# A change to a kernel

A Trainium2 kernel in raw Bass. Each change is traced through the code before it is run; then its result is given, and at the end why.

## The inputs

From the reference program:

~~~python
kernel_name = 'mk_perceiver_d4_seqx_r4_e7b688'
~~~

The reference program's inputs, by name, type and shape:

~~~text
x: float32 [32, 32, 256]
ctx_1024: float32 [32, 257, 256]
mask_BxS2_ff1: float32 [32, 257]
L0_xattn_wq: float32 [256, 256]
L0_xattn_wk: float32 [256, 256]
L0_xattn_wv: float32 [256, 256]
L0_xattn_ln_gamma: float32 [256]
L0_xattn_ln_beta: float32 [256]
L0_xattn_dense_w: float32 [256, 256]
L0_xattn_dense_b: float32 [256]
L0_attn_W_Q: float32 [256, 256]
L0_attn_W_K: float32 [256, 256]
L0_attn_W_V: float32 [256, 256]
L0_attn_W_O: float32 [256, 256]
L0_ffn_scale: float32 [256]
L0_ffn_centroids: float32 [8, 256]
L0_ffn_up_w: float32 [8, 256, 1024]
L0_ffn_down_w: float32 [8, 512, 256]
L1_xattn_ln_g: float32 [256]
L1_xattn_ln_b: float32 [256]
L1_xattn_cln_g: float32 [256]
L1_xattn_cln_b: float32 [256]
L1_xattn_Wq: float32 [256, 1024]
L1_xattn_Wkv: float32 [256, 128]
L1_xattn_Wo: float32 [1024, 256]
L1_xattn_Wff1: float32 [256, 2048]
L1_xattn_Wff2: float32 [1024, 256]
L1_attn_W_attn: float32 [1536, 256]
L1_attn_W_proj: float32 [256, 1024]
L1_ffn_gate_w: float32 [8, 256]
L1_ffn_gate_b: float32 [8]
L1_ffn_w1: float32 [8, 256, 1024]
L1_ffn_b1: float32 [8, 1024]
L1_ffn_w3: float32 [8, 256, 1024]
L1_ffn_b3: float32 [8, 1024]
L1_ffn_w2: float32 [8, 512, 256]
L1_ffn_b2: float32 [8, 256]
L1_ffn_sw1: float32 [256, 1024]
L1_ffn_sb1: float32 [1024]
L1_ffn_sw3: float32 [256, 1024]
L1_ffn_sb3: float32 [1024]
L1_ffn_sw2: float32 [512, 256]
L1_ffn_sb2: float32 [256]
L2_xattn_Wq: float32 [256, 256]
L2_xattn_bq: float32 [256]
L2_xattn_Wk: float32 [256, 256]
L2_xattn_bk: float32 [256]
L2_xattn_Wv: float32 [256, 256]
L2_xattn_bv: float32 [256]
L2_xattn_Wo: float32 [256, 256]
L2_xattn_bo: float32 [256]
L2_attn_w_q: float32 [256, 256]
L2_attn_w_k: float32 [256, 64]
L2_attn_w_v: float32 [256, 64]
L2_attn_w_o: float32 [256, 256]
L2_ffn_gate_w: float32 [8, 256]
L2_ffn_expert_w: float32 [8, 256, 256]
L3_xattn_Wq: float32 [256, 512]
L3_xattn_Wkv: float32 [256, 1024]
L3_xattn_Wout: float32 [512, 256]
L3_xattn_gm: float32 [256]
L3_xattn_bm: float32 [256]
L3_xattn_gl: float32 [256]
L3_xattn_bl: float32 [256]
L3_attn_Wq: float32 [256, 256]
L3_attn_Wk: float32 [256, 256]
L3_attn_Wv: float32 [256, 256]
L3_attn_gq: float32 [16]
L3_attn_gk: float32 [16]
L3_attn_Wo: float32 [256, 256]
L3_attn_bo: float32 [256]
L3_attn_ln_w: float32 [256]
L3_attn_ln_b: float32 [256]
L3_ffn_Wg: float32 [256, 6]
L3_ffn_bg: float32 [6]
L3_ffn_W1: float32 [6, 256, 512]
L3_ffn_b1: float32 [6, 512]
L3_ffn_W2: float32 [6, 512, 256]
L3_ffn_b2: float32 [6, 256]
~~~

## The kernel

This version passes the check below. Parts that the changes do not touch are left out, as marked.

~~~python
from contextlib import ExitStack
import concourse.bass as bass
import numpy as np
from concourse import mybir
F32 = mybir.dt.float32
ALU = mybir.AluOpType
ACT = mybir.ActivationFunctionType
AX = mybir.AxisListType
P = 128
B, S, D = 32, 32, 256
CTX = 257
NT = B * S // P
# ... lines 13 to 15 left out
LAYERS = list(range(12))
# ... lines 17 to 27 stand in the diff
        self.HT = self.sb("HT", [P, C, NT * P])
        self.weights = [self.sb("weights0", [P, 6424]), self.sb("weights1", [P, 10640])]
        self.consts = self.sb("consts", [P, 3 * P + NT * NT + 25])
        self.ident, self.lower = self.consts[:, 0:P], self.consts[:, P:2 * P]
        self.before = self.consts[:, 2 * P:2 * P + NT * NT].rearrange("p (a b) -> p a b", b=NT)
# ... lines 33 to 35 left out
        self.eps = self.sb("eps", [P, 3])
        self.dve_step = Steps(self, "dve_step")
        self.act_step = Steps(self, "act_step")
        self.pool_step = Steps(self, "pool_step")
        self.stats = self.sb("stats", [P, NT, 6])
        self.moments = self.sb("moments", [P, NT, 2])
# ... lines 42 to 45 left out
        self.PS = es.enter_context(nc.psum_tensor("PS", [P, 8, 512], F32))
        self.consts_in = self.sem("consts_in")
        self.eps_set = self.sem("eps_set")
        self.weights_in = [self.sem(f"weights_in{i}") for i in range(12)]
        self.eps5, self.eps10, self.eps6 = (self.eps[:, i:i + 1] for i in range(3))
# ... lines 51 to 72 stand in the diff
    if layer not in EXPERTS:
# ... lines 74 to 76 left out
class Arena:
    def __init__(self, core, layer):
        self.mem, self.at = core.weights[layer % 2], after_slots(layer)
# ... lines 80 to 99 left out
class Steps:
    def __init__(self, core, name):
        self.sem, self.n, self.i = core.sem(name), 0, None
    def enter(self, i, per):
        self.i, self.per, self.k = i, per, 0
    def leave(self, trips):
        assert self.k == self.per, (self.k, self.per)
        self.n, self.i = self.n + trips * self.per, None
    def __call__(self, eng, instruction):
        instruction.then_inc(self.sem, 1)
        if self.i is None:
            self.n += 1
            eng.wait_ge(self.sem, self.n)
        else:
            self.k += 1
            eng.wait_ge(self.sem, self.i * self.per + (self.n + self.k))
class Norm:
    def __init__(self, core):
        self.core = core
        self.moments_done = core.sem("norm_moments_done")
        self.std_done = core.sem("norm_std_done")
# ... lines 121 to 123 left out
# ... lines 124 to 130 stand in the diff
            for t in range(NT):
                done = nc.vector.bn_stats(c.stats[:, t, :], src[:, t, :])
# ... lines 133 to 135 left out
    def rows(self, dve, src, dst, rows_done):
        c, nc = self.core, self.core.nc
        if not isinstance(rows_done, tuple):
            for t in range(NT):
                nc.vector.tensor_scalar(dst[:, t, :], src[:, t, :], c.moments[:, t, 0:1], c.rstd[:, t:t + 1],
                                        ALU.subtract, ALU.mult).then_inc(rows_done, 1)
            return
        dve_done, _ = rows_done
        self.shifts_dve += 1
        nc.vector.scalar_tensor_tensor(c.shift[:], c.moments[:, :, 0], -1.0, c.rstd[:], ALU.mult, ALU.mult).then_inc(self.shift_done, 1)
# ... lines 146 to 150 left out
        _, act_done = rows_done
# ... lines 152 to 155 left out
    def wait_rows(self, eng, rows_done):
        dve_done, act_done = rows_done
        eng.wait_ge(dve_done, len(ROWS_BY_DVE))
        eng.wait_ge(act_done, len(ROWS_BY_ACT))
    def statistics(self, dve):
        c, nc = self.core, self.core.nc
        for t in range(NT):
            done = nc.vector.bn_aggr(c.moments[:, t, :], c.stats[:, t, :])
        done.then_inc(self.moments_done, 1)
        self.deviations(dve)
    def take(self, dve, written, tiles):
        c, nc = self.core, self.core.nc
        if written is not None:
            c.dve_step(dve, written)
        for t in tiles:
# ... lines 171 to 177 stand in the diff
        self.uses_dve += 1
        dve.wait_ge(self.std_done, self.uses_dve)
        c.dve_step(dve, nc.vector.reciprocal(c.rstd[:], c.std[:]))
    def load_table(self, act):
        act.wait_ge(self.core.eps_set, 1)
# ... lines 183 to 185 left out
    def vector_again(self, dve, src, dst, rows_done):
        dve.sem_inc(self.moments_done, 1)
        self.deviations(dve)
        self.rows(dve, src, dst, rows_done)
    def scalar(self, act, eps, scale=1.0):
# ... lines 191 to 196 left out
        self.core = core
# ... lines 198 to 248 left out
    def ready(self, eng, key, half=1):
# ... lines 250 to 256 left out
    def __init__(self, core, es, name, kind, scale, kv_heads=16):
        self.core, self.name, self.kind, self.scale = core, name, kind, scale
# ... lines 259 to 261 left out
        sem = lambda n: core.sem(f"{name}_{n}")
# ... lines 263 to 533 left out
class Rotation:
    def __init__(self, core, es, at, pairs, cos, sin, rows_ready):
        self.core, self.at, self.pairs, self.rows_ready = core, at, pairs, rows_ready
# ... lines 537 to 546 left out
    def combine(self, dve, t):
# ... lines 548 to 551 left out
        if at.kv_heads == 16:
            rows = self.pairs(at.QK[:, t, :])
            first, second = rows[:, 0], rows[:, 1]
# ... lines 555 to 559 left out
        first, second = rows[:, 0], rows[:, 1]
# ... lines 561 to 563 left out
        first, second = (rows[:, k].rearrange("p (k r) d -> p k r d", r=each) for k in range(2))
# ... lines 565 to 570 left out
class Places:
    def __init__(self, core, es, name, experts, choices):
        self.core, self.E, self.K, self.T = core, experts, choices, choices * NT + experts - 1
        E, T = self.E, self.T
        sb = lambda x, shape, dt=F32: es.enter_context(core.nc.sbuf_tensor(f"{name}_{x}", shape, dt))
        self.ones = sb("ones", [P, P])
        self.tile_counts, self.before = sb("tile_counts", [P, NT, E]), sb("before", [P, NT, E])
        self.pairs = sb("pairs", [P, NT, E, NT])
        self.count, self.tiles, self.start = sb("count", [P, E]), sb("tiles", [P, E]), sb("start", [P, E])
# ... lines 580 to 583 left out
        self.counted, self.done = core.sem(f"{name}_counted"), core.sem(f"{name}_weights_placed")
# ... lines 585 to 646 left out
    def mark_columns(self, dve, columns):
# ... lines 648 to 655 left out
        for k in range(K):
            tiles = slice(k * NT, (k + 1) * NT)
# ... lines 658 to 686 left out
class SortedExperts:
    def __init__(self, core, es, name, layer, kind, choices, shared=False):
        self.core, self.name, self.kind, self.layer = core, name, kind, layer
        self.E, self.K, self.S = EXPERTS[layer][0] - shared, choices, NT * shared
# ... lines 691 to 700 left out
        sem = lambda x: core.sem(f"{name}_{x}")
# ... lines 702 to 726 left out
        self.weights = [self.views(slot) for slot in self.slots]
# ... lines 728 to 742 left out
    def over(self, eng, first, turn, last, steps=0):
# ... lines 744 to 761 left out
    def load(self, sp, rows, rows_done):
        S, T, places, dram = self.S, self.T, self.places, self.core.dram
        up_dram, down_dram = (dram[f"experts{self.layer}_{x}"].rearrange("e p n -> (e p) n") for x in ("up", "down"))
        for half in range(2):
            tiles = slice(4 * half, 4 * half + 4)
# ... lines 767 to 792 left out
        nc, S, T, places = self.core.nc, self.S, self.T, self.places
# ... lines 794 to 815 left out
        nc, PS, S, U = self.core.nc, self.core.PS, self.S, self.units
# ... lines 817 to 883 left out
        nc, PS, S = self.core.nc, self.core.PS, self.S
# ... lines 885 to 919 left out
    def vector(self, dve, between=lambda n: None, final=False):
        nc, PS, X, S, step = self.core.nc, self.core.PS, self.core.X, self.S, self.core.dve_step
# ... lines 922 to 967 left out
        for g in range(NT // 2):
            x, tiles = X[:, 2 * g:2 * g + 2, :], (2 * g, 2 * g + 1)
# ... lines 970 to 991 left out
        last = nc.tensor.matmul(PS[:, 4, t * n:(t + 1) * n], xT[:, c, t * P:(t + 1) * P], wg[:, c, :], start=(c == 0), stop=(c == 1))
# ... lines 993 to 1001 left out
def over_batches(eng, first, turn, last, enter=None, leave=None):
# ... lines 1003 to 1017 left out
        self.core = core
        self.mean, self.rstd = core.sb("ctx_mean", [P, B, 2]), core.sb("ctx_rstd", [P, B, 2])
        self.shift = core.sb("ctx_shift", [P, B, 2])
        self.last, self.lastT = core.sb("ctx_last", [B, D]), core.sb("ctx_lastT", [P, C, B])
# ... lines 1022 to 1029 left out
        self.stats = self.core.sb(name + "_ctx_stats", [P, B, 2, 6], es)
# ... lines 1031 to 1108 left out
def l0_cross(core, load_next):
    nc, PS, norm, dve_step, act_step = core.nc, core.PS, core.norm, core.dve_step, core.act_step
    R = 32
    PAIRS = P // R
# ... lines 1113 to 1125 left out
    with ExitStack() as es:
# ... lines 1127 to 1156 left out
        q_rows, q_flipped, q_copied = core.sem("l0x_q_rows"), core.sem("l0x_q_flipped"), core.sem("l0x_q_copied")
# ... lines 1158 to 1164 stand in the diff
        def _(sp):
            sp.dma_start(ctxT[0][:], core.dram["ctxT"][0]).then_inc(ctx_in[0], 16)
            sp.dma_start(core.X[:], core.dram["x"].rearrange("(t p) d -> p t d", p=P)).then_inc(core.x_in, 16)
            sp.dma_start(core.consts[:], core.dram["consts"]).then_inc(core.consts_in, 16)
            sp.dma_start(ctxT[1][:], core.dram["ctxT"][1]).then_inc(ctx_in[1], 16)
            sp.dma_start(core.weights[0][:, FIRST_PARTS[2]:FIRST_PARTS[3]], core.dram["pack0"][:, FIRST_PARTS[2]:FIRST_PARTS[3]]).then_inc(core.rest_in, 16)
            for b in range(2, SLOTS):
                sp.dma_start(ctxT[b][:], core.dram["ctxT"][b]).then_inc(ctx_in[b], 16)
            load_next(sp)
            for b in range(SLOTS, B):
                sp.wait_ge(values_done, b - SLOTS + 1)
                sp.dma_start(ctxT[b % SLOTS][:], core.dram["ctxT"][b]).then_inc(ctx_in[b % SLOTS], 16)
# ... lines 1177 to 1478 left out
        def _(dve):
# ... lines 1480 to 1490 left out
            def keep(b):
                dve.wait_ge(kv_done, b + 1)
                A, tmp = PS[:, 4 + b % 2, 0:C * RW].rearrange("p (c r) -> p c r", c=C), kv_tmp[b % 2]
                first = nc.vector.tensor_tensor(tmp[:].rearrange("p c (m d) -> p c m d", d=R), bcast(A[:, :, 0:R], 2, PAIRS),
# ... lines 1495 to 1613 left out
            for pair, bank in enumerate((2, 3, 6, 7)):
                norm.take(dve, add_out(pair, bank), (2 * pair, 2 * pair + 1))
def l0_self(core, load_next):
    nc, norm, flip, dve_step = core.nc, core.norm, core.flip, core.dve_step
# ... lines 1618 to 1620 left out
    with ExitStack() as es:
        at = SelfAttention(core, es, "l0a", "softmax", 16.0 ** -0.5)
        def pairs(rows):
# ... lines 1624 to 1635 stand in the diff
            flip.tensor(pe, core.H, rows_done)
            flip.ready(pe, "pe")
            at.project_tensor(pe, core.HT, core.HT, wqk, wv)
            at.attend_tensor(pe, wo)
        @block.gpsimd
        def _(pool):
            pool.wait_ge(core.weights_in[1], 16)
            at.set_ones(pool, batch_of)
# ... lines 1644 to 1649 stand in the diff
            at.copy_projections(act, side_of)
            at.attend_scalar(act, batch_of)
# ... lines 1652 to 1657 stand in the diff
            dve.wait_ge(core.weights_in[1], 16)
            for t in range(NT + 1):
                if t < NT:
                    rotation.products(dve, t)
                if t >= 1:
                    rotation.combine(dve, t - 1)
                if t == 6:
                    at.turn_vector(dve, 0, side_of)
            at.turn_vector(dve, 1, side_of)
            at.attend_vector(dve, causal)
def l0_feed_forward(core, load_next):
    nc, PS, norm, flip, dve_step = core.nc, core.PS, core.norm, core.flip, core.dve_step
    E = EXPERTS[2][0]
    w = core.arena(2)
    cent, scale, number = w.take(C, E), w.take(D), w.take(E)
    with ExitStack() as es:
# ... lines 1674 to 1680 left out
# ... lines 1681 to 1689 stand in the diff
        def _(pool):
            ex.places.name_rows(pool)
# ... lines 1692 to 1697 stand in the diff
            pe.wait_ge(dist_ready, 1)
            for c in range(C):
                nc.tensor.matmul(PS[:, 4, NT * E:NT * E + E], ones[:], cent2[:, c, :], start=(c == 0), stop=(c == 1))
            router_tensor(core, pe, XT, centm2, dist_done)
            ex.places.tensor(pe, gate, gate_done)
            core.keep_busy(7, 10)
            ex.places.find_tensor(pe, ex.gathered)
            core.keep_busy(7, 8)
            ex.tensor(pe, XT)
# ... lines 1707 to 1712 stand in the diff
                last = nc.scalar.activation(squares[:, t, :], core.H[:, t, :], ACT.Square, accum_out=size[:, t:t + 1])
            core.act_step(act, last)
            nc.scalar.activation(size[:], size[:], ACT.Sqrt, bias=core.eps6, scale=1.0 / D).then_inc(rooted, 1)
            flip.scalar(act, XT)
            for t in range(NT):
                act.wait_ge(rms_rows, t + 1)
                last = nc.scalar.activation(squares[:, t, :], R[:, t, 0:D], ACT.Square, accum_out=lengths[:, t:t + 1])
            last.then_inc(lengths_done, 1)
            ex.scalar(act)
# ... lines 1722 to 1727 stand in the diff
            dve.wait_ge(core.weights_in[2], 16)
# ... lines 1729 to 1752 left out
def l1_cross(core, load_next):
    nc, PS, norm, flip, dve_step, cn = core.nc, core.PS, core.norm, core.flip, core.dve_step, core.ctx_norm
# ... lines 1755 to 1763 left out
    with ExitStack() as es:
        sb = lambda n, shape: core.sb("l1x_" + n, shape, es)
        some = lambda n, shape, k=2: [sb(f"{n}{i}", shape) for i in range(k)]
        sem = lambda n: core.sem("l1x_" + n)
# ... lines 1768 to 1787 left out
# ... lines 1788 to 1800 stand in the diff
                sp.dma_start(ctxT[b][:], core.dram["ctxT"][b]).then_inc(ctxT_in[b], 16)
# ... lines 1802 to 1808 left out
            for b in range(B):
# ... lines 1810 to 1813 left out
                if b + 2 < B:
                    sp.dma_start(ctxT[b % 2][:], core.dram["ctxT"][b + 2]).then_inc(ctxT_in[b % 2], 16)
                    sp.dma_start(rstd[b % 2][:], cn.row_of(b + 2, 0)).then_inc(rstd_in[b % 2], 16)
        @block.gpsimd
        def _(pool):
            nc.gpsimd.memset(mean_of[:], 1.0 / D)
            pool.wait_ge(core.weights_in[3], 16)
            for c in range(C):
                done = nc.gpsimd.tensor_scalar(scaled_kv[:, c, :], wkv[:, c, :], cln_g[:, c:c + 1], None, ALU.mult)
            done.then_inc(scaled_done, 1)
            for b in range(B):
                for n in range(2):
                    pool.wait_ge(total_done, 2 * b + n + 1)
                    p = probs[b % 2][:, 2 * n:2 * n + 2, 0:KEYS]
# ... lines 1828 to 1833 stand in the diff
# ... lines 1834 to 1958 left out
# ... lines 1959 to 1964 stand in the diff
# ... lines 1965 to 1999 left out
# ... lines 2000 to 2005 stand in the diff
# ... lines 2006 to 2038 left out
            def weights(b, n):
# ... lines 2040 to 2056 left out
            def add_out(tiles):
                first, n = tiles[0], len(tiles)
# ... lines 2059 to 2090 left out
def l1_self(core, load_next):
# ... lines 2092 to 2094 left out
    PAIRS = 2 * NT
# ... lines 2096 to 2103 left out
    with ExitStack() as es:
        sb = lambda n, shape: core.sb("l1a_" + n, shape, es)
        two = lambda n, shape: [sb(f"{n}{i}", shape) for i in range(2)]
        sem = lambda n: core.sem("l1a_" + n)
# ... lines 2108 to 2115 left out
        ones_set, values_spread = sem("ones_set"), sem("values_spread")
# ... lines 2117 to 2123 stand in the diff
            half, at = divmod(m, BLOCKS)
# ... lines 2125 to 2130 stand in the diff
            pool.wait_ge(core.weights_in[4], 16)
            for i in range(2):
                last = nc.gpsimd.tensor_copy(blocks[i][:, :, :, 16], bcast(batch_of, 1, 16))
            last.then_inc(ones_set, 1)
            for n in range(PAIRS):
                pool.wait_ge(topped, n + 1)
                s = scores[n % 2][:].rearrange("p i h k -> p (i h) k")
# ... lines 2138 to 2143 stand in the diff
            flip.tensor(pe, core.H, rows_done)
# ... lines 2145 to 2229 left out
        def copy_block(eng, m, multiply, copy, copied):
            half, (what, at) = kind_of(m)
            eng.wait_ge(block_done, m + 1)
# ... lines 2233 to 2239 left out
                done = copy(V[:, at:at + 2, :].rearrange("p t d -> p (t d)"), bank)
# ... lines 2241 to 2246 stand in the diff
# ... lines 2247 to 2272 left out
# ... lines 2273 to 2278 stand in the diff
            dve.wait_ge(core.weights_in[4], 16)
# ... lines 2280 to 2336 left out
def l1_feed_forward(core, load_next):
    nc, PS, norm, flip, dve_step = core.nc, core.PS, core.norm, core.flip, core.dve_step
    E = EXPERTS[5][0] - 1
    w = core.arena(5)
    wg, bg, number = w.take(C, E), w.take(E), w.take(E)
    with ExitStack() as es:
# ... lines 2343 to 2345 left out
        first, second, chosen = sb("first", [P, NT, E]), sb("second", [P, NT, E]), sb("chosen", [P, NT, E])
# ... lines 2347 to 2349 left out
# ... lines 2350 to 2358 stand in the diff
        @block.gpsimd
        def _(pool):
            ex.places.name_rows(pool)
            pool.wait_ge(shared_b2_in, 16)
            norm.wait_rows(pool, rows_done)
            nc.gpsimd.tensor_tensor(core.X[:], core.X[:], bcast(shared_b2[:], 1, NT), ALU.add).then_inc(shared_out, 1)
# ... lines 2365 to 2370 stand in the diff
            flip.tensor(pe, core.H, rows_done)
            router_tensor(core, pe, core.HT, wg, routed)
            pe.wait_ge(core.shared_in, 32)
            def between(n):
                if n == 0:
                    ex.places.tensor(pe, chosen, chosen_done)
                elif n == 4:
                    ex.places.find_tensor(pe, ex.gathered)
            ex.tensor(pe, core.HT, between)
# ... lines 2380 to 2385 stand in the diff
            act.wait_ge(shifted, 1)
            nc.scalar.activation(scores[:], scores[:], ACT.Exp).then_inc(exps_done, 1)
            act.wait_ge(core.shared_in, 32)
            def between(n):
                if n == 3:
                    act.wait_ge(ex.places.done, 1)
                    act.wait_ge(ex.shares_done, 2)
                if 3 <= n < 7:
                    ex.diagonals(act, share, (2 * (n - 3), 2 * (n - 3) + 1))
            ex.scalar(act, between)
            norm.load_table(act)
# ... lines 2397 to 2402 stand in the diff
            flip.vector(dve, core.HT)
            dve.wait_ge(core.weights_in[5], 16)
# ... lines 2405 to 2413 left out
            first_best(core, dve, biased, number, best, place, first)
            dve_step(dve, nc.vector.scalar_tensor_tensor(biased[:], first[:], NEG, biased[:], ALU.mult, ALU.add))
            first_best(core, dve, biased, number, best, place, second)
            nc.vector.tensor_tensor(chosen[:], first[:], second[:], ALU.add).then_inc(chosen_done, 1)
# ... lines 2418 to 2433 left out
def l2_cross(core, load_next):
    nc, PS, norm, flip, dve_step = core.nc, core.PS, core.norm, core.flip, core.dve_step
# ... lines 2436 to 2442 left out
    R = 32
    with ExitStack() as es:
        sb = lambda n, shape: core.sb("l2x_" + n, shape, es)
        some = lambda n, shape, k=2: [sb(f"{n}{i}", shape) for i in range(k)]
        sem = lambda n: core.sem("l2x_" + n)
# ... lines 2448 to 2463 left out
# ... lines 2464 to 2472 stand in the diff
            sp.dma_start(last_v_dram, last_raw[:]).then_inc(last_stored, 16)
            sp.wait_ge(last_stored, 16)
            for b in range(1, B):
                if b > 1:
                    sp.wait_ge(k_done, 2 * (b - 2) + 2)
                    sp.wait_ge(v_done, b - 1)
                    sp.dma_start(ctxT[b % 2][:], core.dram["ctxT"][b]).then_inc(ctx_in[b % 2], 16)
                if b <= 4:
                    if b > 1:
                        sp.wait_ge(V_last_in, 16 * (b - 1))
                    rows = slice(8 * (b - 1), 8 * b)
                    sp.dma_start(V_last[:, rows, :], last_v_dram[rows, :].unsqueeze(0).to_broadcast([P, 8, D])).then_inc(V_last_in, 16)
                elif b == 5:
                    load_next(sp)
        @block.gpsimd
        def _(pool):
            pool.wait_ge(core.weights_in[6], 16)
            nc.gpsimd.tensor_scalar(q_scale[:], half_of, -scale, None, ALU.mult).then_inc(q_scale_set, 1)
            pool.wait_ge(q_scale_set, 1)
            nc.gpsimd.tensor_tensor(q_bias[:], bcast(bq, 2, 2), bcast(q_scale[:], 1, C), ALU.mult).then_inc(q_bias_set, 1)
            pool.wait_ge(core.x_in, 16)
            norm.wait_rows(pool, rows_done)
            nc.gpsimd.tensor_tensor(core.X[:], core.X[:], bcast(bo, 1, NT), ALU.add).then_inc(x_shifted, 1)
            for b in range(B):
                for n in range(2):
                    pool.wait_ge(total_done, 2 * b + n + 1)
                    p = probs[b % 2][:, 2 * n:2 * n + 2, 0:2 * P]
# ... lines 2500 to 2505 stand in the diff
# ... lines 2506 to 2600 left out
# ... lines 2601 to 2606 stand in the diff
# ... lines 2607 to 2614 left out
            def copy_keys(b):
                for n, o in enumerate((1, 0)):
# ... lines 2617 to 2641 left out
# ... lines 2642 to 2647 stand in the diff
            dve.wait_ge(core.weights_in[6], 16)
# ... lines 2649 to 2667 left out
            def weights(b):
# ... lines 2669 to 2711 left out
def l2_self(core, load_next):
    nc, norm, flip, dve_step = core.nc, core.norm, core.flip, core.dve_step
# ... lines 2714 to 2719 left out
    with ExitStack() as es:
# ... lines 2721 to 2726 left out
# ... lines 2727 to 2738 stand in the diff
            flip.tensor(pe, core.H, rows_done)
            flip.ready(pe, "pe")
            at.project_tensor(pe, core.HT, core.HT, wqk, wv)
            at.attend_tensor(pe, wo)
        @block.gpsimd
        def _(pool):
            pool.wait_ge(core.weights_in[7], 16)
            at.set_ones(pool, batch_of)
# ... lines 2747 to 2752 stand in the diff
            at.copy_projections(act, side_of, squares, size, bias=core.eps5, scale=1.0 / 16)
            at.attend_scalar(act, batch_of)
# ... lines 2755 to 2760 stand in the diff
            dve.wait_ge(core.weights_in[7], 16)
# ... lines 2762 to 2777 left out
def l2_feed_forward(core, load_next):
    nc, PS, norm, flip, dve_step = core.nc, core.PS, core.norm, core.flip, core.dve_step
    E = 8
    w = core.arena(8)
    experts, wg, number = w.take(C, E * D), w.take(C, E), w.take(E)
    with ExitStack() as es:
# ... lines 2784 to 2786 left out
# ... lines 2787 to 2798 stand in the diff
# ... lines 2799 to 2820 left out
# ... lines 2821 to 2832 stand in the diff
# ... lines 2833 to 2835 left out
            dve.wait_ge(core.weights_in[8], 16)
            dve.wait_ge(routed, 1)
            dve_step(dve, nc.vector.tensor_copy(scores[:], PS[:, 4, 0:NT * E].rearrange("p (t e) -> p t e", e=E)))
            dve.sem_inc(summed, 4)
            first_best(core, dve, scores, number, best, place, gate)
            with dve.Fori(0, E // 2) as i:
                dve_step.enter(i, 2)
# ... lines 2843 to 2854 left out
def l3_cross(core, load_next):
# ... lines 2856 to 2865 left out
    with ExitStack() as es:
        sb = lambda n, shape: core.sb("l3x_" + n, shape, es)
        two = lambda n, shape: [sb(f"{n}{i}", shape) for i in range(2)]
        sem = lambda n: core.sem("l3x_" + n)
# ... lines 2870 to 2887 left out
# ... lines 2888 to 2898 stand in the diff
                sp.dma_start(ctxT[b % 2][:], core.dram["ctxT"][b]).then_inc(ctxT_in[b % 2], 16)
# ... lines 2900 to 2914 left out
            for b in range(2, B):
# ... lines 2916 to 2918 left out
# ... lines 2919 to 2924 stand in the diff
# ... lines 2925 to 3014 left out
# ... lines 3015 to 3020 stand in the diff
# ... lines 3021 to 3072 left out
                nc.scalar.activation(OT[:, m, 0:512], PS[:, m % 2, :], ACT.Identity, bias=v_bias[:, m:m + 1]).then_inc(out_act, 1)
# ... lines 3074 to 3079 stand in the diff
            flip.vector(dve, core.HT, gl, bl)
# ... lines 3081 to 3125 left out
            for tiles in ((0, 1), (2, 3), (4, 5), (6,), (7,)):
                first, n = tiles[0], len(tiles)
# ... lines 3128 to 3133 left out
        def _(pool):
# ... lines 3135 to 3158 left out
            def weights(b):
# ... lines 3160 to 3177 left out
def l3_self(core, load_next):
    nc, norm, flip, dve_step = core.nc, core.norm, core.flip, core.dve_step
# ... lines 3180 to 3184 left out
    with ExitStack() as es:
# ... lines 3186 to 3193 left out
        normed_done = core.sem("l3a_normed_done"), core.sem("l3a_normed_done_act")
# ... lines 3195 to 3206 stand in the diff
            flip.tensor(pe, core.H, rows_done)
            flip.tensor(pe, at.Q, normed_done)
            flip.ready(pe, "pe")
            at.project_tensor(pe, at.QT, core.HT, wqk, wv)
            at.attend_tensor(pe, wo)
        @block.gpsimd
        def _(pool):
            pool.wait_ge(core.weights_in[10], 16)
            at.set_ones(pool, batch_of)
            norm.wait_rows(pool, normed_done)
            nc.gpsimd.tensor_tensor(core.X[:], core.X[:], bcast(bo, 1, NT), ALU.add).then_inc(biased, 1)
            for t in range(NT):
                pool.wait_ge(at.qk_rows, t + 1)
                if t >= 2:
                    pool.wait_ge(gates_done, t - 1)
                four = lambda m: m.rearrange("p (k h d) -> p k h d", k=2, h=16)
                nc.gpsimd.tensor_tensor(four(products[t % 2][:]), four(at.QK[:, t, :]), bcast(gate, 2, 16), ALU.mult).then_inc(products_done, 1)
# ... lines 3224 to 3229 stand in the diff
            norm.scalar_twice(act)
            norm.scalar_rows(act, core.X, at.Q, normed_done)
            act.wait_ge(core.weights_in[10], 16)
            flip.scalar(act, at.QT, ln_w, ln_b)
            at.copy_projections(act, side_of, squares, size)
            act.wait_ge(shift_set, 1)
            at.attend_scalar(act, batch_of, gated)
# ... lines 3237 to 3242 stand in the diff
            flip.vector(dve, core.HT)
            norm.vector_again(dve, core.X, at.Q, normed_done)
            dve.wait_ge(core.weights_in[10], 16)
# ... lines 3246 to 3268 left out
def l3_feed_forward(core, load_next):
    nc, PS, norm, flip, dve_step = core.nc, core.PS, core.norm, core.flip, core.dve_step
    E = EXPERTS[11][0]
    w = core.arena(11)
    wg, bg, number = w.take(C, E), w.take(E), w.take(E)
    with ExitStack() as es:
# ... lines 3275 to 3277 left out
        first, second, chosen = sb("first", [P, NT, E]), sb("second", [P, NT, E]), sb("chosen", [P, NT, E])
        best, next_best, place, odds = sb("best", [P, NT]), sb("next_best", [P, NT]), sb("place", [P, NT]), sb("odds", [P, NT])
        rows_done = core.sem("l3f_rows_done"), core.sem("l3f_rows_done_act")
# ... lines 3281 to 3289 stand in the diff
                rows = slice(2 * g * P, 2 * (g + 1) * P)
                sp.wait_ge(ex.summed, g + 1)
                sp.dma_start(core.dram["out"][rows, :].rearrange("(t p) d -> p t d", p=P), core.X[:, 2 * g:2 * g + 2, :]).then_inc(out_stored, 16)
            sp.wait_ge(out_stored, 16 * (NT // 2))
        @block.gpsimd
        def _(pool):
            ex.places.name_rows(pool)
# ... lines 3297 to 3302 stand in the diff
            flip.tensor(pe, core.H, rows_done)
            router_tensor(core, pe, core.HT, wg, routed)
            core.keep_busy(5, 6)
            ex.places.tensor(pe, chosen, chosen_done)
            core.keep_busy(0, 18)
            ex.places.find_tensor(pe, ex.gathered)
            core.keep_busy(7, 8)
# ... lines 3310 to 3315 stand in the diff
            act.wait_ge(gap_done, 1)
            nc.scalar.activation(odds[:], odds[:], ACT.Exp).then_inc(odds_done, 1)
            act.wait_ge(weighed, 1)
            ex.diagonals(act, (best, odds), range(NT))
            ex.scalar(act)
# ... lines 3321 to 3326 stand in the diff
            flip.vector(dve, core.HT)
            dve.wait_ge(core.weights_in[11], 16)
            dve.wait_ge(routed, 1)
            dve_step(dve, nc.vector.tensor_tensor(logits[:], PS[:, 4, 0:NT * E].rearrange("p (t e) -> p t e", e=E), bcast(bg, 1, NT), ALU.add))
            first_best(core, dve, logits, number, best, place, first)
            dve_step(dve, nc.vector.scalar_tensor_tensor(logits[:], first[:], NEG, logits[:], ALU.mult, ALU.add))
            first_best(core, dve, logits, number, next_best, place, second)
            nc.vector.tensor_tensor(odds[:], next_best[:], best[:], ALU.subtract).then_inc(gap_done, 1)
            nc.vector.tensor_tensor(chosen[:], first[:], second[:], ALU.add).then_inc(chosen_done, 1)
            ex.places.place_rows(dve, (first, second))
# ... lines 3337 to 3344 left out
# ... lines 3345 to 3361 stand in the diff
        loads = [lambda sp, k=k: load_weights(core, sp, k) for k in LAYERS] + [lambda sp: None]
# ... lines 3363 to 3369 stand in the diff
# ... lines 3370 to 3459 left out
def kernel(**inputs):
# ... lines 3461 to 3464 left out
    dram = {n: nc.dram_tensor(f"in_{n}_dram", v.shape, F32, kind="ExternalInput").ap() for n, v in arrays.items()}
    dram["out"] = nc.dram_tensor("out_0_dram", (B * S, D), F32, kind="ExternalOutput").ap()
# ... lines 3467 to 3469 left out
~~~

## The check

Each version is built for the chip and then run in the instruction-level simulator with its race detector on. The run must end, and the outputs must be finite and agree with the reference within bounds. A version can fail by a data race, a semaphore race, a deadlock, NaN or inf, wrong values, a read of memory that it has not written, or a refusal by the build. The simulator fills memory that was never written with NaN and refuses most reads of bytes that still belong to an earlier tile.

## Change 1, to the kernel above

~~~diff
--- before.py
+++ after.py
@@ -17,11 +17,12 @@
 ROWS_BY_DVE, ROWS_BY_ACT = (0, 2, 4, 6, 7), (1, 3, 5)
 EXPERTS = {2: (8, 3072, 0), 5: (9, 5136, D), 11: (6, 2052, D)}
 SHARED = 5
+STAGE_SEMS = (150, 203)
 FIRST_PARTS = (0, 4 * D, 4 * D + 2 * D + 8 + P + 2 * B + 1 + C * B, 4 * D + 2 * D + 8 + P + 2 * B + 1 + C * B + 5 * D)
 class Core:
     def __init__(self, nc, es, dram):
         self.nc, self.es, self.dram = nc, es, dram
-        self.sems = []
+        self.sems, self.stages = [], None
         self.X = self.sb("X", [P, NT, D])
         self.tagged = self.sb("tagged", [P, NT, D + 1])
         self.H = self.tagged[:, :, 0:D]
@@ -51,22 +52,45 @@
         self.x_in = self.sem("x_in")
         self.shared_in = self.sem("shared_in")
         self.vectors_in, self.rest_in = self.sem("vectors_in"), self.sem("rest_in")
+        self.left = self.sem("left")
         self.norm = Norm(self)
         self.flip = Flip(self)
         self.ctx_norm = ContextNorm(self)
-        self.sems = []
+        self.sems, self.stages = [], 0
+        self.block = es.enter_context(nc.Block())
     def sb(self, name, shape, es=None):
         return (es or self.es).enter_context(self.nc.sbuf_tensor(name, shape, F32))
     def sem(self, name):
-        self.sems.append(self.nc.alloc_semaphore(name=name))
+        num = None if self.stages is None else STAGE_SEMS[self.stages % 2] + len(self.sems)
+        self.sems.append(self.nc.alloc_semaphore(name=name, num=num))
         return self.sems[-1]
     def keep_busy(self, bank, matmuls):
         for _ in range(matmuls):
             self.nc.tensor.matmul(self.PS[:, bank, 0:2 * P], self.ident, self.consts[:, 0:2 * P], start=True, stop=True)
-    def free_sems(self):
-        self.nc.clear_and_free_semaphores(self.sems)
+    def enter(self, eng):
+        if self.stages:
+            eng.wait_ge(self.left, 5 * self.stages)
+    def leave(self):
+        nc, left, sems, others = self.nc, self.left, self.sems, 5 * self.stages + 4
+        @self.block.sync
+        def _(sp):
+            sp.drain().then_inc(left, 1)
+        @self.block.tensor
+        def _(pe):
+            pe.drain().then_inc(left, 1)
+        @self.block.scalar
+        def _(act):
+            act.drain().then_inc(left, 1)
+        @self.block.vector
+        def _(dve):
+            dve.drain().then_inc(left, 1)
+        @self.block.gpsimd
+        def _(pool):
+            pool.wait_ge(left, others)
+            nc.clear_and_free_semaphores(sems)
+            pool.drain().then_inc(left, 1)
         self.sems = []
-        self.nc.all_engine_barrier()
+        self.stages += 1
     def arena(self, layer):
         return Arena(self, layer)
 def after_slots(layer):
@@ -124,7 +148,6 @@
     def vector(self, dve, src, dst, rows_done):
         c, nc = self.core, self.core.nc
         if src is c.X and self.taken:
-            dve.sem_inc(self.moments_done, 1)
             self.deviations(dve)
             self.taken = False
         else:
@@ -171,7 +194,9 @@
             done = nc.vector.bn_stats(c.stats[:, t, :], c.X[:, t, :])
         c.dve_step(dve, done)
         for t in tiles:
-            nc.vector.bn_aggr(c.moments[:, t, :], c.stats[:, t, :])
+            done = nc.vector.bn_aggr(c.moments[:, t, :], c.stats[:, t, :])
+        if tiles[-1] == NT - 1:
+            done.then_inc(self.moments_done, 1)
         self.taken = True
     def deviations(self, dve):
         c, nc = self.core, self.core.nc
@@ -1158,7 +1183,7 @@
         att_done, att_rows, att_flipped, turned = core.sem("l0x_att_done"), core.sem("l0x_att_rows"), core.sem("l0x_att_flipped"), core.sem("l0x_turned")
         ar_flipped, ar_copied = core.sem("l0x_ar_flipped"), core.sem("l0x_ar_copied")
         out_done, out_std = core.sem("l0x_out_done"), core.sem("l0x_out_std")
-        block = es.enter_context(nc.Block())
+        block = core.block
         def att_bank(t):
             return t % 2 if t >= 6 else 6 + t % 2
         @block.sync
@@ -1624,12 +1649,14 @@
             return rows.rearrange("p (h d two) -> p two h d", d=8, two=2)
         rotation = Rotation(core, es, at, pairs, cos, sin, at.qk_copied)
         rows_done = core.sem("l0a_rows_done"), core.sem("l0a_rows_done_act")
-        block = es.enter_context(nc.Block())
+        block = core.block
         @block.sync
         def _(sp):
+            core.enter(sp)
             load_next(sp)
         @block.tensor
         def _(pe):
+            core.enter(pe)
             pe.wait_ge(core.consts_in, 16)
             core.keep_busy(7, 2)
             pe.wait_ge(core.weights_in[1], 16)
@@ -1644,6 +1671,7 @@
             at.attend_gpsimd(pool, batch_of)
         @block.scalar
         def _(act):
+            core.enter(act)
             norm.scalar(act, core.eps5)
             norm.scalar_rows(act, core.X, core.H, rows_done)
             flip.scalar(act, core.HT)
@@ -1652,6 +1680,7 @@
             norm.load_table(act)
         @block.vector
         def _(dve):
+            core.enter(dve)
             dve.wait_ge(core.x_in, 16)
             norm.vector(dve, core.X, core.H, rows_done)
             flip.vector(dve, core.HT)
@@ -1681,9 +1710,10 @@
         rooted, lengths_done = core.sem("l0f_ms_rooted"), core.sem("l0f_lengths_done")
         dist_ready, dist_done = core.sem("l0f_dist_ready"), core.sem("l0f_dist_done")
         gate_done = core.sem("l0f_gate_done")
-        block = es.enter_context(nc.Block())
+        block = core.block
         @block.sync
         def _(sp):
+            core.enter(sp)
             load_next(sp)
             ex.load(sp, R, rms_rows)
         @block.gpsimd
@@ -1692,6 +1722,7 @@
             ex.move_rows(pool)
         @block.tensor
         def _(pe):
+            core.enter(pe)
             pe.wait_ge(core.consts_in, 16)
             core.keep_busy(7, 10)
             flip.tensor(pe, R, rms_rows)
@@ -1707,6 +1738,7 @@
             core.keep_busy(0, 28)
         @block.scalar
         def _(act):
+            core.enter(act)
             norm.scalar(act, core.eps5)
             for t in range(NT):
                 act.wait_ge(rows_done, t + 1)
@@ -1722,6 +1754,7 @@
             norm.load_table(act)
         @block.vector
         def _(dve):
+            core.enter(dve)
             nc.vector.memset(ones[:], 1.0)
             dve.wait_ge(core.x_in, 16)
             norm.vector(dve, core.X, core.H, rows_done)
@@ -1788,13 +1821,14 @@
         sim_done, top_done, exps_done, total_done, probs_done = (sem(n) for n in ("sim_done", "top_done", "exps_done", "total_done", "probs_done"))
         pt_done, pt_copied_act, pt_copied_dve = (sem(n) for n in ("pt_done", "pt_copied_act", "pt_copied_dve"))
         pv_done, out_copied, out_done = sem("pv_done"), sem("out_copied"), sem("out_done")
-        block = es.enter_context(nc.Block())
+        block = core.block
         def ff_bank(t):
             return t % 3 if t < NT - 1 else 7
         def out_bank(t):
             return (6, 6, 5, 5, 4, 4, 1, 2)[t]
         @block.sync
         def _(sp):
+            core.enter(sp)
             cn.load(sp, slots)
             load_next(sp)
             for b in range(2):
@@ -1828,6 +1862,7 @@
                     nc.gpsimd.tensor_tensor(p, p, bcast(total[b % 2][:, 2 * n:2 * n + 2], 2, KEYS), ALU.mult).then_inc(probs_done, 1)
         @block.tensor
         def _(pe):
+            core.enter(pe)
             pe.wait_ge(core.consts_in, 16)
             core.keep_busy(7, 2)
             pe.wait_ge(core.weights_in[3], 16)
@@ -1959,6 +1994,7 @@
             core.keep_busy(0, 4)
         @block.scalar
         def _(act):
+            core.enter(act)
             act.wait_ge(core.weights_in[3], 16)
             norm.scalar_twice(act)
             norm.scalar_rows(act, core.X, core.H, normed_done)
@@ -2000,6 +2036,7 @@
             norm.load_table(act)
         @block.vector
         def _(dve):
+            core.enter(dve)
             dve.wait_ge(core.x_in, 16)
             norm.vector(dve, core.X, core.H, normed_done)
             dve.wait_ge(core.weights_in[3], 16)
@@ -2117,7 +2154,7 @@
         scores_done, scores_read, topped, shifted, exps_done = (sem(n) for n in ("scores_done", "scores_read", "topped", "shifted", "exps_done"))
         probsT_done, out_done, inverted, normed, turned = (sem(n) for n in ("probsT_done", "out_done", "inverted", "normed", "turned"))
         proj_done, added = sem("proj_done"), sem("added")
-        block = es.enter_context(nc.Block())
+        block = core.block
         def bank_of(m):
             return 4 + m % 4 if m < BLOCKS else 7
         def kind_of(m):
@@ -2125,6 +2162,7 @@
             return half, ("keys", at) if at < C else ("queries", at - C) if at < C + QB else ("values", 4 * half + 2 * (at - C - QB))
         @block.sync
         def _(sp):
+            core.enter(sp)
             load_next(sp)
         @block.gpsimd
         def _(pool):
@@ -2138,6 +2176,7 @@
                 nc.gpsimd.tensor_tensor(s, s, bcast(top[n % 2][:].rearrange("p i h -> p (i h)"), 2, S), ALU.subtract).then_inc(shifted, 1)
         @block.tensor
         def _(pe):
+            core.enter(pe)
             pe.wait_ge(core.consts_in, 16)
             core.keep_busy(7, 2)
             pe.wait_ge(core.weights_in[4], 16)
@@ -2241,6 +2280,7 @@
             done.then_inc(copied, 1)
         @block.scalar
         def _(act):
+            core.enter(act)
             norm.scalar(act, core.eps5)
             norm.scalar_rows(act, core.X, core.H, rows_done)
             flip.scalar(act, core.HT)
@@ -2273,6 +2313,7 @@
             norm.load_table(act)
         @block.vector
         def _(dve):
+            core.enter(dve)
             dve.wait_ge(core.x_in, 16)
             norm.vector(dve, core.X, core.H, rows_done)
             flip.vector(dve, core.HT)
@@ -2350,9 +2391,10 @@
         routed, chosen_done = core.sem("l1f_routed"), core.sem("l1f_chosen_done")
         shifted, exps_done, shared_out = core.sem("l1f_shifted"), core.sem("l1f_exps_done"), core.sem("l1f_shared_biased")
         shared_b2, shared_b2_in = sb("shared_b2", [P, D]), core.sem("l1f_shared_b2_in")
-        block = es.enter_context(nc.Block())
+        block = core.block
         @block.sync
         def _(sp):
+            core.enter(sp)
             sp.dma_start(shared_b2[:], core.dram["experts5_down"][E, :, 4 * D:5 * D]).then_inc(shared_b2_in, 16)
             load_next(sp)
             ex.load(sp, core.H, rows_done)
@@ -2365,6 +2407,7 @@
             ex.move_rows(pool)
         @block.tensor
         def _(pe):
+            core.enter(pe)
             pe.wait_ge(core.consts_in, 16)
             core.keep_busy(7, 3)
             pe.wait_ge(core.weights_in[5], 16)
@@ -2380,6 +2423,7 @@
             core.keep_busy(5, 3)
         @block.scalar
         def _(act):
+            core.enter(act)
             norm.scalar(act, core.eps5)
             norm.scalar_rows(act, core.X, core.H, rows_done)
             flip.scalar(act, core.HT)
@@ -2397,6 +2441,7 @@
             ex.gather_rows(act, range(1, NT, 2))
         @block.vector
         def _(dve):
+            core.enter(dve)
             nc.vector.memset(ex.places.ones[:], 1.0)
             dve.wait_ge(core.x_in, 16)
             norm.vector(dve, core.X, core.H, rows_done)
@@ -2464,9 +2509,10 @@
         last_v_dram = nc.dram_tensor("l2x_last_v_dram", (B, D), F32).ap()
         pt_done, pt_copied_act, pt_copied_dve = sem("pt_done"), sem("pt_copied_act"), sem("pt_copied_dve")
         pv_done, first_half_done, at_done, out_done = (sem(n) for n in ("pv_done", "first_half_done", "at_done", "out_done"))
-        block = es.enter_context(nc.Block())
+        block = core.block
         @block.sync
         def _(sp):
+            core.enter(sp)
             for b in range(2):
                 sp.dma_start(ctxT[b][:], core.dram["ctxT"][b]).then_inc(ctx_in[b], 16)
             sp.wait_ge(last_raw_done, 1)
@@ -2500,6 +2546,7 @@
                     nc.gpsimd.tensor_tensor(p, p, bcast(total[b % 2][:, 2 * n:2 * n + 2], 2, 2 * P), ALU.mult).then_inc(probs_done, 1)
         @block.tensor
         def _(pe):
+            core.enter(pe)
             pe.wait_ge(core.consts_in, 16)
             core.keep_busy(6, 3)
             pe.wait_ge(core.weights_in[6], 16)
@@ -2601,6 +2648,7 @@
             core.keep_busy(4, 4)
         @block.scalar
         def _(act):
+            core.enter(act)
             norm.scalar(act, core.eps5)
             norm.scalar_rows(act, core.X, core.H, rows_done)
             act.wait_ge(last_v_done, 1)
@@ -2642,6 +2690,7 @@
             norm.load_table(act)
         @block.vector
         def _(dve):
+            core.enter(dve)
             dve.wait_ge(core.x_in, 16)
             norm.vector(dve, core.X, core.H, rows_done)
             flip.vector(dve, core.HT)
@@ -2727,12 +2776,14 @@
         def pairs(rows):
             return rows.rearrange("p (h two d) -> p two h d", two=2, d=8)
         rotation = Rotation(core, es, at, pairs, cos, sin, normed)
-        block = es.enter_context(nc.Block())
+        block = core.block
         @block.sync
         def _(sp):
+            core.enter(sp)
             load_next(sp)
         @block.tensor
         def _(pe):
+            core.enter(pe)
             pe.wait_ge(core.consts_in, 16)
             core.keep_busy(7, 3)
             pe.wait_ge(core.weights_in[7], 16)
@@ -2747,6 +2798,7 @@
             at.attend_gpsimd(pool, batch_of, allowed=allowed)
         @block.scalar
         def _(act):
+            core.enter(act)
             norm.scalar(act, core.eps5)
             norm.scalar_rows(act, core.X, core.H, rows_done)
             flip.scalar(act, core.HT)
@@ -2755,6 +2807,7 @@
             norm.load_table(act)
         @block.vector
         def _(dve):
+            core.enter(dve)
             dve.wait_ge(core.x_in, 16)
             norm.vector(dve, core.X, core.H, rows_done)
             flip.vector(dve, core.HT)
@@ -2787,12 +2840,14 @@
         rows_done = core.sem("l2f_rows_done"), core.sem("l2f_rows_done_act")
         routed = core.sem("l2f_routed")
         expert_done, summed = core.sem("l2f_expert_done"), core.sem("l2f_summed")
-        block = es.enter_context(nc.Block())
+        block = core.block
         @block.sync
         def _(sp):
+            core.enter(sp)
             load_next(sp)
         @block.tensor
         def _(pe):
+            core.enter(pe)
             pe.wait_ge(core.consts_in, 16)
             core.keep_busy(7, 2)
             pe.wait_ge(core.weights_in[8], 16)
@@ -2821,12 +2876,14 @@
             core.keep_busy(5, 4)
         @block.scalar
         def _(act):
+            core.enter(act)
             norm.scalar(act, core.eps5)
             norm.scalar_rows(act, core.X, core.H, rows_done)
             flip.scalar(act, core.HT)
             norm.load_table(act)
         @block.vector
         def _(dve):
+            core.enter(dve)
             dve.sem_inc(summed, 4)
             dve.wait_ge(core.x_in, 16)
             norm.vector(dve, core.X, core.H, rows_done)
@@ -2888,11 +2945,12 @@
         pt_done, pt_copied, rest_copied = sem("pt_done"), sem("pt_copied"), sem("rest_copied")
         pv_done, px_copied, out_done, out_act, out_dve, proj_done = (sem(n) for n in ("pv_done", "px_copied", "out_done", "out_act", "out_dve", "proj_done"))
         last_stored, last_dram = sem("last_stored"), nc.dram_tensor("last_dram", (B, D), F32).ap()
-        block = es.enter_context(nc.Block())
+        block = core.block
         def out_bank(t):
             return 4 + t // 2 if t < NT - 1 else 2
         @block.sync
         def _(sp):
+            core.enter(sp)
             def load_natural(b):
                 sp.dma_start(ctx[b % 2][:], core.dram["ctx"][b, 0:2 * P, :].rearrange("(h p) d -> p h d", p=P)).then_inc(ctx_in[b % 2], 16)
             def load_transposed(b):
@@ -2919,6 +2977,7 @@
                 load_natural(b)
         @block.tensor
         def _(pe):
+            core.enter(pe)
             pe.wait_ge(core.consts_in, 16)
             core.keep_busy(7, 2)
             pe.wait_ge(core.weights_in[9], 16)
@@ -3015,6 +3074,7 @@
             core.keep_busy(0, 4)
         @block.scalar
         def _(act):
+            core.enter(act)
             act.wait_ge(core.weights_in[9], 16)
             norm.scalar_twice(act)
             norm.scalar_rows(act, core.X, core.H, normed_done)
@@ -3074,6 +3134,7 @@
             norm.load_table(act)
         @block.vector
         def _(dve):
+            core.enter(dve)
             dve.wait_ge(core.x_in, 16)
             norm.vector(dve, core.X, core.H, normed_done)
             dve.wait_ge(core.weights_in[9], 16)
@@ -3195,12 +3256,14 @@
         shift_set = core.sem("l3a_shift_set")
         products_done, gates_done, gated = core.sem("l3a_products_done"), core.sem("l3a_gates_done"), core.sem("l3a_gated")
         biased = core.sem("l3a_biased")
-        block = es.enter_context(nc.Block())
+        block = core.block
         @block.sync
         def _(sp):
+            core.enter(sp)
             load_next(sp)
         @block.tensor
         def _(pe):
+            core.enter(pe)
             pe.wait_ge(core.consts_in, 16)
             core.keep_busy(7, 3)
             pe.wait_ge(core.weights_in[10], 16)
@@ -3224,6 +3287,7 @@
             at.attend_gpsimd(pool, batch_of, factor=gates[:, :, 0:16], gated=gated)
         @block.scalar
         def _(act):
+            core.enter(act)
             norm.scalar(act, core.eps5)
             norm.scalar_rows(act, core.X, core.H, rows_done)
             flip.scalar(act, core.HT)
@@ -3237,6 +3301,7 @@
             norm.load_table(act)
         @block.vector
         def _(dve):
+            core.enter(dve)
             nc.vector.memset(shift[:], -sharp * threshold).then_inc(shift_set, 1)
             dve.wait_ge(core.x_in, 16)
             norm.vector(dve, core.X, core.H, rows_done)
@@ -3281,9 +3346,10 @@
         routed, chosen_done = core.sem("l3f_routed"), core.sem("l3f_chosen_done")
         out_stored = core.sem("out_stored")
         gap_done, odds_done, weighed = core.sem("l3f_gap_done"), core.sem("l3f_odds_done"), core.sem("l3f_weighed")
-        block = es.enter_context(nc.Block())
+        block = core.block
         @block.sync
         def _(sp):
+            core.enter(sp)
             load_next(sp)
             ex.load(sp, core.H, rows_done)
             for g in range(NT // 2):
@@ -3297,6 +3363,7 @@
             ex.move_rows(pool)
         @block.tensor
         def _(pe):
+            core.enter(pe)
             pe.wait_ge(core.consts_in, 16)
             core.keep_busy(7, 3)
             pe.wait_ge(core.weights_in[11], 16)
@@ -3310,6 +3377,7 @@
             ex.tensor(pe, core.HT)
         @block.scalar
         def _(act):
+            core.enter(act)
             norm.scalar(act, core.eps5)
             norm.scalar_rows(act, core.X, core.H, rows_done)
             flip.scalar(act, core.HT)
@@ -3321,6 +3389,7 @@
             ex.gather_rows(act, range(1, NT, 2))
         @block.vector
         def _(dve):
+            core.enter(dve)
             nc.vector.memset(ex.places.ones[:], 1.0)
             dve.wait_ge(core.x_in, 16)
             norm.vector(dve, core.X, core.H, rows_done)
@@ -3345,17 +3414,16 @@
             ex.vector(dve, final=True)
 SUBLAYERS = [l0_cross, l0_self, l0_feed_forward, l1_cross, l1_self, l1_feed_forward, l2_cross, l2_self, l2_feed_forward, l3_cross, l3_self, l3_feed_forward]
 def begin(core):
-    nc = core.nc
-    with nc.Block(no_gpsimd_drain=True) as block:
-        @block.sync
-        def _(sp):
-            for first, last, done in zip(FIRST_PARTS, FIRST_PARTS[1:], (core.weights_in[0], core.vectors_in)):
-                sp.dma_start(core.weights[0][:, first:last], core.dram["pack0"][:, first:last]).then_inc(done, 16)
-        @block.vector
-        def _(dve):
-            for i, value in enumerate((1e-5, 1e-10, 1e-6)):
-                done = nc.vector.memset(core.eps[:, i:i + 1], value)
-            done.then_inc(core.eps_set, 1)
+    nc, block = core.nc, core.block
+    @block.sync
+    def _(sp):
+        for first, last, done in zip(FIRST_PARTS, FIRST_PARTS[1:], (core.weights_in[0], core.vectors_in)):
+            sp.dma_start(core.weights[0][:, first:last], core.dram["pack0"][:, first:last]).then_inc(done, 16)
+    @block.vector
+    def _(dve):
+        for i, value in enumerate((1e-5, 1e-10, 1e-6)):
+            done = nc.vector.memset(core.eps[:, i:i + 1], value)
+        done.then_inc(core.eps_set, 1)
 def program(nc, dram):
     with ExitStack() as es:
         core = Core(nc, es, dram)
@@ -3363,7 +3431,7 @@
         begin(core)
         for n, k in enumerate(LAYERS):
             SUBLAYERS[k](core, loads[n + 1])
-            core.free_sems()
+            core.leave()
 def by_chunk(w):
     return w.reshape(-1, P, w.shape[1]).transpose(1, 0, 2).reshape(P, -1)
 def to_all(v):
~~~

### Trace

1. Hunks in order.
- `STAGE_SEMS = (150, 203)`; `stages` is None, then 0.
- `Core.__init__` adds the persistent semaphore `left` and enters one `nc.Block()`.
- `sem` passes `num` = base of the stage parity + index. `free_sems` with its `all_engine_barrier` becomes `enter` and `leave`.
- `Norm.vector` drops `dve.sem_inc(self.moments_done, 1)` on the taken path. `take` puts that increment on the last `bn_aggr` when `tiles[-1] == NT - 1`.
- `l0_cross`: only the block changes.
- The eleven later sublayers: `block = core.block`, and `core.enter` on SP, PE, ACT and DVE, none on Pool.
- `begin` uses the shared block. `program` calls `core.leave()`.

2. Handshake values. In stage 0, `enter` emits nothing. At its end SP, PE, ACT and DVE each drain and add 1, so `left` = 4. Pool does `pool.wait_ge(left, 0 + 4)`, clears, drains and adds 1: 5. In stage 1 four engines wait for 5, then Pool waits for 9 and ends at 10. A middle stage, 6: wait for 30, Pool waits for 34, end 35. Stage 11: wait for 55, Pool waits for 59, end 60.

3. Can a wait on `left` be met by the wrong increments? Pool's 9 needs four increments beyond 5. Each engine gives exactly one per stage, and none reaches its stage 2 increment before `left` is 10, which needs Pool. So 9 means all four stage 1 drains. Likewise 5n is the full sum of all stages before n. `left` was allocated before `self.sems = []`, so no clear reaches it.

4. Does Pool need `enter`? Its stage n+1 code follows `pool.wait_ge(left, others)` and its own drain in its own stream. For example `nc.gpsimd.memset(mean_of[:], 1.0 / D)` in `l1_cross` runs after the other four have left the earlier stage, and after `pool.drain()`. The missing line is covered.

5. Is any other engine without the gate? SP, PE, ACT and DVE have it in l0_self, l0_feed_forward, l1_cross, l1_self, l1_feed_forward, l2_cross, l2_self, l2_feed_forward, l3_cross, l3_self and l3_feed_forward. Each stands as the first line of its function, ahead of `memset(ones[:], 1.0)` and `memset(shift[:], ...)`, whose bytes an earlier stage's tiles may have held. SBUF reuse is therefore ordered.

6. Is the completion real? The increments sit on drains; the Trainium skill (PSUM page) says an increment on a trailing nop is no completion signal, while a drain waits for the engine to go idle. So PSUM banks and X written by the last DVE or PE work are settled before 5n.

7. DMAs are not covered by `sp.drain()`. Which could be outstanding at a stage end? `load_next(sp)` increments persistent `weights_in[k]`, waited for by the next stage, and writes `weights[k % 2]`, whose earlier readers belong to stage k-2. The stage's input loads (`ctx_in`, `ctxT_in`, `rstd_in`, `V_last_in`) feed consumers that must wait for 16 per trip before reading; `last_stored` and `out_stored` are awaited by SP. Consumers drain afterwards. The waits for `ex.move_rows(pool)` DMAs are left out; their results are needed by `ex.gathered` users, but the exact lines do not show.

8. Clear against Pool's own increments: Pool does not drain before `clear_and_free_semaphores(sems)`. Could a Pool instruction increment a stage semaphore after the clear? Of the visible ones, these are consumed elsewhere: `probs_done` before the transposes, `shifted` before the exponentials, `products_done` by DVE, by their names and counts. A consumer waits, later drains, and only then is 5n+4 reached. The consumer lines are partly left out, so a small residue stays.

9. Semaphore numbers. Stage 0 uses 150 upward, stage 1 203 upward, stage 2 again 150 upward, after stage 0 freed them at trace time. Each half has 53 numbers, 150 to 202 and 203 to 255, ending exactly at the 256 the Trainium skill gives a core. Do `num=None` allocations fall below 150? Allocation policy is not shown. About 40 persistent ones exist. The largest stage's count is left out too.

10. When are the callbacks traced? `enter` reads `self.stages` inside the callback. Traced on decoration, it is 0 to 11. The code already relies on trace-time state in order: `c.dve_step` counts and `self.taken` are used across functions. `leave` copies `sems` and `others` before resetting, which works in either mode. Repeated `@block.sync` on one block must append, also after a `dve.Fori`; builder behaviour is not shown, so no fault rests on it.

11. `moments_done`. `l0_cross` takes pairs (0,1), (2,3), (4,5), (6,7); only the last has `tiles[-1] == 7`, giving one increment. In `l3_cross` the groups end with (7,), one increment; `SortedExperts` goes over g = 0..3 and ends at (6,7). Then `vector` on X goes straight to `deviations`, total unchanged: one per use. Groups in left-out sublayers are not shown, but every tile must be taken, so 7 appears once; only a group order putting 7 earlier would signal too soon.

12. Is signalling early safe? ACT's read of `moments` comes in the next stage after `enter`, hence after all DVE work. The last group's increment rides on DVE's last `bn_aggr`, and earlier groups lie before `c.dve_step(dve, done)`, the same form as `statistics`. DVE reads moments itself after `dve.wait_ge(self.std_done, ...)`, which depends on that completion. This in fact replaces what the barrier's drain had supplied. `vector_again` keeps its `sem_inc`, coming after its own `deviations`, with counts intact.

13. `std` and `rstd`: across a stage boundary the next ACT write of `std` sits behind `left`, after the reciprocal that `c.dve_step` awaited. No write-after-read gap.

14. `begin` loses its block end. What relied on it? `eps` is read by ACT; `load_table` has `act.wait_ge(self.core.eps_set, 1)`. The memset increment is on the third `memset`, and DVE completes in order. `weights[0]` parts have `weights_in[0]` and `vectors_in`. SP's further loads write other tiles or the disjoint column range from `FIRST_PARTS[2]`. `l0_cross`'s first ACT lines are left out, but the explicit semaphore fits their need.

15. Weighing: the count on `left` closes exactly, all gates are present, and the norm signal keeps its total. The riskiest new ordering is Pool's clear of stage semaphores without a barrier, closed by `pool.wait_ge(left, others)`. What remains open is builder behaviour with one long block, the semaphore numbers, and Pool DMAs in left-out lines. The forecast is a pass.

Verdict before the run: it passes the check (chance of passing: 77 in 100).

### Result

The version passed the check. It also gave the right result on a Trainium2 chip.

## Why change 1 passed

A near version failed with a data race:

~~~text
RaceCondition: Single-core race (core 0)
READ(moments) without proper synchronization with prior op WRITE(moments) which is DVE instruction #427, but this READ is only synchronized with DVE instructions through #426.
Prior Instruction I-2940 : DVE BNStatsAggregate wait:S[dve_step]>=67 out=[dt.float32@moments_set+12:[[16, 128], [1, 2]]] in=[dt.float32@stats_set+36:[[48, 128], [1, 6]]] 
Current Instruction I-3562 : ACT Activation wait:S[norm_moments_done]>=2 out=[dt.float32@std_set:[[8, 128], [1, 8]]] in=[dt.float32@moments_set+1:[[16, 128], [2, 8]], dt.float32@eps_set:[[3, 128], [1, 1]], 1, 0] func=ActivationFunctionType.Sqrt  update:S[norm_std_done]++1
~~~

From that version to this one:

~~~diff
--- before.py
+++ after.py
@@ -75,19 +75,19 @@
         @self.block.sync
         def _(sp):
-            sp.sem_inc(left, 1)
+            sp.drain().then_inc(left, 1)
         @self.block.tensor
         def _(pe):
-            pe.sem_inc(left, 1)
+            pe.drain().then_inc(left, 1)
         @self.block.scalar
         def _(act):
-            act.sem_inc(left, 1)
+            act.drain().then_inc(left, 1)
         @self.block.vector
         def _(dve):
-            dve.sem_inc(left, 1)
+            dve.drain().then_inc(left, 1)
         @self.block.gpsimd
         def _(pool):
             pool.wait_ge(left, others)
             nc.clear_and_free_semaphores(sems)
-            pool.sem_inc(left, 1)
+            pool.drain().then_inc(left, 1)
         self.sems = []
         self.stages += 1
@@ -149,5 +149,4 @@
         c, nc = self.core, self.core.nc
         if src is c.X and self.taken:
-            dve.sem_inc(self.moments_done, 1)
             self.deviations(dve)
             self.taken = False
@@ -196,5 +195,7 @@
         c.dve_step(dve, done)
         for t in tiles:
-            nc.vector.bn_aggr(c.moments[:, t, :], c.stats[:, t, :])
+            done = nc.vector.bn_aggr(c.moments[:, t, :], c.stats[:, t, :])
+        if tiles[-1] == NT - 1:
+            done.then_inc(self.moments_done, 1)
         self.taken = True
     def deviations(self, dve):
~~~

The version removes the barrier between stages and lets `left` carry the order. The easiest place to break was the hand-over of `moments` to ACT. In the near version `dve.sem_inc(self.moments_done, 1)` opened the next stage on the taken path, and the `bn_aggr` calls of `take` carried no increment. The message names the pair: I-2940, the DVE BNStatsAggregate (#427), writes `moments`; I-3562, the ACT Sqrt activation, waits `norm_moments_done>=2` and is ordered only through #426. A `sem_inc` that follows an engine instruction, with no covering wait or drain between, does not say that the instruction has finished. The PSUM page states this rule for a trailing nop: the increment must sit on the producer or on a drain.

Two edits supply that. The increment now rides on the `bn_aggr` itself, `done.then_inc(self.moments_done, 1)` under `tiles[-1] == NT - 1`, so it comes once per full set of eight tiles and the count stays. And `left` is raised by `dve.drain().then_inc(left, 1)`, so a stage is left with its DVE work complete. The run does not separate the two edits; either looks enough for this pair. The drains of the other engines guard other SBUF and PSUM reuse and Pool's clear.

The trace in hindsight. Steps 6, 11 and 12 decided it: completion is carried by drains, and the moved increment keeps its count and sits on the last writer. Step 8 is right that the printed code has no Pool drain before the clear; its drain comes after. Step 12's "replaces what the barrier's drain had supplied" guesses at the builder, since the barrier's inside is not printed. Recounted: 4, 5, 9, 10, 30, 34, 35, 55, 59, 60 hold, as do eleven gated sublayers and 53 numbers per half. A false statement is in step 12: it says that the `sem_inc` of `vector_again` comes after its own `deviations`. The code has `dve.sem_inc(self.moments_done, 1)` before `self.deviations(dve)`; what it follows is the `deviations` of the earlier `norm.vector` call, which had already waited for `std_done`. The count is intact, so the verdict is not touched. Steps 7, 8, 9, 10, 11 and 14 rest partly on left-out lines or on the builder. The result settles the shared block, the numbering and the Pool doubts for this program.

To carry over. When an all-engine barrier is replaced by semaphore counts, check that each increment sits on the producing instruction, on a later compute instruction of its engine or on a drain, or comes behind a wait or drain that covers the producer, and that any bare `sem_inc` which relied on the barrier has such cover or has moved to the last writer.
